# A change to a kernel

A Trainium2 kernel in raw Bass. Each change is traced through the code before it is run; then its result is given, and at the end why.

## The inputs

From the reference program:

~~~python
kernel_name = 'mk_flamingo_gated_d2_seqx_r8_8b44d5'
~~~

The reference program's inputs, by name, type and shape:

~~~text
x: float32 [8, 128, 256]
ctx_2048: float32 [8, 128, 256]
g_xattn: float32 [2]
g_ffn: float32 [2]
L0_xattn_ssm_kernel: float32 [16, 256]
L0_xattn_D: float32 [16]
L0_ffn_gate_w: float32 [32, 256]
L0_ffn_w_gate_up: float32 [32, 256, 352]
L0_ffn_w_down: float32 [32, 176, 256]
L0_ffn_ws_gate_up: float32 [256, 704]
L0_ffn_ws_down: float32 [352, 256]
L1_xattn_encoding: float32 [2, 1, 1, 256, 8]
L1_xattn_Wq: float32 [128, 128]
L1_xattn_bq: float32 [128]
L1_xattn_Wk: float32 [128, 128]
L1_xattn_bk: float32 [128]
L1_xattn_Wv: float32 [128, 128]
L1_xattn_bv: float32 [128]
L1_xattn_Wm: float32 [128, 128]
L1_xattn_bm: float32 [128]
L1_ffn_router_w: float32 [256, 8]
L1_ffn_Wa: float32 [8, 256, 128]
L1_ffn_Wb: float32 [8, 128, 256]
~~~

## The kernel

This version passes the check below. Parts that the changes do not touch are left out, as marked.

~~~python
from contextlib import ExitStack
import concourse.bass as bass
from concourse import mybir
F32 = mybir.dt.float32
BF16 = mybir.dt.bfloat16
I32 = mybir.dt.int32
U16 = mybir.dt.uint16
ALU = mybir.AluOpType
ACT = mybir.ActivationFunctionType
AX = mybir.AxisListType.X
B, S, L = 8, 128, 256
P = 128
LB = L // P
T = B * S
NH, HD = 16, 8
# ... lines 16 to 21 left out
MC, TC = 32, CAP - 32
# ... lines 23 to 28 left out
E1, TOPK1 = 8, 2
# ... lines 30 to 32 left out
UN = NH // 2
LEAD = 12
def build(nc, x, ctx_in, g_xattn, g_ffn, ssm, dskip, gate_w, wgu, wdn, wsgu, wsdn, enc,
          wq, bq, wk, bk, wv, bv, wm, bm, rw, wa, wb, out):
    es = ExitStack()
    with es:
        def sb(name, shape, dt=F32):
            return es.enter_context(nc.sbuf_tensor(name, shape, dt))
        def sem(name):
            return es.enter_context(nc.semaphore(name))
        kpad_d = nc.dram_tensor("kpad_d", [NH, P + L], F32, kind="Internal")
        rows_d = nc.dram_tensor("rows_d", [T + 1, RW0], F32, kind="Internal")
        kparts_d = nc.dram_tensor("kparts_d", [3, P, T * 2], BF16, kind="Internal")
        qparts_d = nc.dram_tensor("qparts_d", [5, P, T * 2], BF16, kind="Internal")
        X = sb("X", [P, B, L])
        XN = sb("XN", [P, B, L])
        CTX = sb("CTX", [P, B, L])
        XNT = CTX[:, :, :].rearrange("p b l -> p (b l)").rearrange("p (k t) -> p k t", k=LB)
        R1 = sb("R1", [P, 8192])
# ... lines 52 to 56 left out
        SA = sb("SA", [P, 3, T])
        WG = sb("WG", [P, 2 * NW, LB, 2 * INTER])
        WD = sb("WD", [P, 2 * NW, 2, L])
        IDF = sb("IDF", [P, P])
        IDB = sb("IDB", [P, P], BF16)
# ... lines 62 to 65 left out
        PWT = sb("PWT", [P, 2, P])
        BST = R1[0:6, 512:640]
# ... lines 68 to 71 left out
        RW = sb("RW", [P, LB, E1])
# ... lines 73 to 76 left out
        RS = sb("RS", [P, B])
# ... lines 78 to 88 left out
        PS = es.enter_context(nc.psum_tensor("PS", [P, 8, 512], F32))
        def r2(a, n, pat=None, **kw):
            v = R2[:, a:a + n]
            return v.rearrange(pat, **kw) if pat else v
# ... lines 93 to 102 left out
        KR = rope_views(SA[:, :, :].rearrange("p s n -> p (s n)")[:, 0:1024 + 768])
        EB = SA[:, 2, 0:512].rearrange("p (k f c) -> p k f c", k=LB, f=2)
        OH = r2(7632, 768 * B).bitcast(BF16).rearrange("p (b c e) -> p b c e", b=B, c=CAP)
        SGT = r2(3536, 3072, "p (u n) -> p u n", u=6)
        THS2 = r2(6608, 1024, "p (u n) -> p u n", u=2)
        THSX = XN[:, :, :].rearrange("p b l -> p (b l)").rearrange("p (u n) -> p u n", u=4)
        def tile_at(k):
            return 7632 + 896 * k if k < 7 else 3152 + 896 * (k - 7)
        def oht(k):
            return r2(tile_at(k), 512).bitcast(BF16)
        def yparts(k):
            return r2(tile_at(k) + 512, 384).bitcast(BF16).rearrange("p (s n) -> p s n", s=3)
        IOTE = R1[:, 7296:8064].bitcast(BF16).rearrange("p (c e) -> p c e", c=CAP)
        IOTT = r2(14208, 512).bitcast(U16)
        XG = r2(14720, 4 * RW0, "p (s n) -> p s n", s=4)
# ... lines 118 to 124 stand in the diff
        SPARE = [R1[:, i * (WGPAIR + WDPAIR):(i + 1) * (WGPAIR + WDPAIR)] for i in range(3)]
        def upw(n):
            p = n % NPAIR
            if p < NW:
                return WG[:, 2 * p:2 * p + 2, :, :]
            flat = (SPARE[p - NW][:, 0:WGPAIR] if p < 2 * NW else
                    SHW[:, :, :].rearrange("p k f -> p (k f)") if p == 2 * NW else CTXF[:, 0:WGPAIR])
# ... lines 132 to 140 left out
        def small(n):
            a = base[0]
            base[0] += n
            return r2(a, n)
# ... lines 145 to 147 left out
        C2 = small(512).rearrange("p (b g k) -> p b g k", b=B, g=NG)
        RK = small(64).rearrange("p (b g) -> p b g", b=B)
        SC = small(256).rearrange("p (b e) -> p b e", b=B)
        M8 = small(64).rearrange("p (b k) -> p b k", b=B)
        SS = small(256).rearrange("p (b e) -> p b e", b=B)
        EX = small(256).rearrange("p (b e) -> p b e", b=B)
# ... lines 154 to 159 stand in the diff
        SEL = small(256).rearrange("p (b e) -> p b e", b=B)
        VL = small(256)
        PKB = sb("PKB", [P, B, E0], BF16)
# ... lines 163 to 173 left out
        YR = sb("YR", [P, L])
# ... lines 175 to 180 left out
        KST = stacks(R1[:, 0:4096], (r2(8192, 2048), r2(0, 2048)))
        QST = stacks(R1[:, 4096:8192], (r2(10240, 2048), SAF[:, 0:2048]))
        QR = rope_views(WD[:, :, :, :].rearrange("p s f n -> p (s f n)"))
        PX = r2(2048, 4096, "p (s h m n) -> p s h m n", s=4, h=2, m=LB)
# ... lines 185 to 188 left out
        RO = r2(6336, 32, "p (m h) -> p m h", m=LB)
        ON = r2(6400, 256, "p (m d h) -> p m d h", m=LB, d=HD)
        OT = r2(6656, 256)
        TMP = r2(6912, 256)
        SQ = r2(7168, 256)
        OTS = r2(12288, 2048, "p (s q n) -> p s q n", s=2, q=NH // 4)
        V32 = r2(14336, 2048, "p (s m h c) -> p s m h c", s=2, m=LB, h=NH)
# ... lines 196 to 208 stand in the diff
        EQ4 = small4(64).rearrange("p (b e) -> p b e", b=B)
        PF4 = small4(64).rearrange("p (b e) -> p b e", b=B)
        EX4 = small4(64).rearrange("p (b e) -> p b e", b=B)
        C4 = small4(8)
        S4 = small4(8)
        RM4 = sb("RM4", [P, B, E1])
        CP = sb("CP", [P, B, 3, E1], BF16)
        CPT = sb("CPT", [3 * E1, T], BF16)
        SELE = sb("SELE", [3 * E1, E1, P], BF16)
        ld_ctx, ld_x, ld_ssm, ld_w, ld_enc, ld_g, ld_sh = (sem(n) for n in (
            "ld_ctx", "ld_x", "ld_ssm", "ld_w", "ld_enc", "ld_g", "ld_sh"))
        ld_up = [sem(f"ld_up{i}") for i in range(NPAIR)]
        ld_down = [sem(f"ld_down{i}") for i in range(NPAIR)]
        kpad_out, ld_tt, const_ok, kpad_ok = (sem(n) for n in ("kpad_out", "ld_tt", "const_ok", "kpad_ok"))
        cr_ok = sem("cr_ok")
        dve_step, act_step, pool_step = sem("dve_step"), sem("act_step"), sem("pool_step")
        job_pe, job_act = sem("job_pe"), sem("job_act")
        kv_ready, conv_done, z_done, ol_done = sem("kv_ready"), sem("conv_done"), sem("z_done"), sem("ol_done")
        kp_pe, kp_free, kp_parts, kp_out = sem("kp_pe"), sem("kp_free"), sem("kp_parts"), sem("kp_out")
        cast_in, cast_out, k_sum, k_rest = sem("cast_in"), sem("cast_out"), sem("k_sum"), sem("k_rest")
        enc_ok, f_ok = sem("enc_ok"), sem("f_ok")
        ln_var, ln_pow, ln_ok = sem("ln_var"), sem("ln_pow"), sem("ln_ok")
        ot_pe, ot_x = sem("ot_pe"), sem("ot_x")
        rows_out, zrow_out = sem("rows_out"), sem("zrow_out")
        xt_pe, xt_act = sem("xt_pe"), sem("xt_act")
        lg_pe, ss_ok, ex_ok, selb_ok, pos_pe = (sem(n) for n in ("lg_pe", "ss_ok", "ex_ok", "selb_ok", "pos_pe"))
        sh_pe, sh_th, sh_act, sh_bank = sem("sh_pe"), sem("sh_th"), sem("sh_act"), sem("sh_bank")
        oh_ok, oht_ok, ix_pe, ix_ok = (sem(n) for n in ("oh_ok", "oht_ok", "ix_pe", "ix_ok"))
        xg_in = [sem(f"xg_in{i}") for i in range(4)]
        xb_pe, xb_act, gu_pe, th_ok, at_ok, y_pe, y_ok = (sem(n) for n in (
            "xb_pe", "xb_act", "gu_pe", "th_ok", "at_ok", "y_pe", "y_ok"))
        as_ok, at_pe = sem("as_ok"), sem("at_pe")
        vl_ok, exn_ok, wts_out, ws_ok = sem("vl_ok"), sem("exn_ok"), sem("wts_out"), sem("ws_ok")
        ixs_ok, ixt_pe, pad_ok = sem("ixs_ok"), sem("ixt_pe"), sem("pad_ok")
        mo_pe, mo_x = sem("mo_pe"), sem("mo_x")
        qp_pe, qp_free, qp_parts = sem("qp_pe"), sem("qp_free"), sem("qp_parts")
        qp_out = [sem(f"qp_out{c}") for c in range(B // 2)]
        st_in = [sem(f"st_in{s}") for s in range(NPLACE)]
        s_pe, s_max, ms_ok, mt_pe, mr_ok = (sem(n) for n in ("s_pe", "s_max", "ms_ok", "mt_pe", "mr_ok"))
        mrow_in, st_pe, p_ok, pv_pe = (sem(n) for n in ("mrow_in", "st_pe", "p_ok", "pv_pe"))
        on_ok, ont_pe, ot_ok, wm_pe, x3_ok = (sem(n) for n in ("on_ok", "ont_pe", "ot_ok", "wm_pe", "x3_ok"))
# ... lines 250 to 255 stand in the diff
        HB = B // 2
        LN2, LN3, LN4 = 2, 2 + B // 2, 2 + B
        QC = B // 2
        RISE = 4
        EARLY = LEAD - RISE // 2
        NMAX = B * NH // 2
        QBANK = (6, 4, 0)
# ... lines 263 to 268 stand in the diff
        def column(k):
            g, t = divmod(k, 3)
            return 3 * g + 2 if t == 2 else 3 * (2 * (g % 2) + t) + g // 2
        block = es.enter_context(nc.Block())
        @block.sync
        def _(sp):
            sp.dma_start(KPAD[:, P:P + L], ssm).then_inc(ld_ssm, 16)
            sp.dma_start(DSK[:, :], dskip.rearrange("(h a) -> h a", a=1)).then_inc(ld_ssm, 16)
            sp.dma_start(CTX[:, :, :], ctx_in.rearrange("b s l -> s b l")).then_inc(ld_ctx, 16)
            sp.dma_start(X[:, :, :], x.rearrange("b s l -> s b l")).then_inc(ld_x, 16)
# ... lines 279 to 281 left out
            tap = bass.AP(tensor=kpad_d, offset=1, ap=[[1, P], [P + L, NH], [1, L]])
# ... lines 283 to 309 left out
            sp.dma_start(rows_d.ap()[1:T + 1, L:RW0].rearrange("(b s) e -> s b e", b=B), EX).then_inc(wts_out, 16)
            sp.wait_ge(sh_pe, 6)
# ... lines 312 to 324 left out
            sp.dma_start(WA, wa.rearrange("e (k p) r -> p e k r", p=P)).then_inc(ld_ab, 16)
            sp.dma_start(WB, wb.rearrange("e p n -> p e n")).then_inc(ld_ab, 16)
            def stack(b, which):
                for r in range(3):
                    rows = slice(3 * HD * r, 3 * HD * r + 3 * HD)
                    dst, src, part = (KST, kparts_d, 0) if which == "k" else (QST, qparts_d, r)
# ... lines 331 to 348 left out
            sp.wait_ge(kp_out, 16 * QC)
# ... lines 350 to 358 left out
            sp.wait_ge(mo_pe, QC)
# ... lines 360 to 367 left out
            for b in range(B):
                if b + 1 < B:
                    maxrow(b + 1)
                if b + NPLACE < B:
                    sp.wait_ge(st_pe, NH * (b + 1))
                    stack(b + NPLACE, "k")
                    sp.wait_ge(qp_out[(b + NPLACE) // 2], 32)
# ... lines 375 to 385 stand in the diff
            n = [0]
            def done(ins):
                n[0] += 1
                ins.then_inc(pool_step, 1)
                pool.wait_ge(pool_step, n[0])
            done(pool.memset(IDF[:, :], 0.0))
            done(pool.affine_select(out=IDF[:, :], in_=IDF[:, :], compare_op=ALU.not_equal, fill=1.0,
                                    base=0, pattern=[[-1, P]], channel_multiplier=1))
            pool.tensor_copy(IDB[:, :], IDF[:, :]).then_inc(const_ok, 1)
            pool.memset(MH[:, :], -0.5).then_inc(const_ok, 1)
            rk = [0]
            def root(a, z):
# ... lines 398 to 400 left out
                r, v, t = RSB[:, a:z], RSA[:, a:z], RS[:, a:z]
# ... lines 402 to 405 left out
                pool.tensor_tensor(t, t, r, ALU.mult).then_inc(ln_pow, 1)
                pool.wait_ge(ln_pow, rk[0])
            root(0, HB)
            root(HB, B)
            def kpart(c, s):
# ... lines 411 to 413 left out
                dst = KR["a"] if s == 0 else KR["parts"][:, 2, :]
# ... lines 415 to 462 left out
            done(pool.memset(SELE[:, :, :], 0.0))
            for s in range(3):
                done(pool.affine_select(out=SELE[:, :, :], in_=SELE[:, :, :], compare_op=ALU.not_equal,
                                        fill=1.0, base=-s * E1, pattern=[[-1, E1], [0, P]],
                                        channel_multiplier=1))
            for c in range(QC):
                root(2 * c, 2 * c + 2)
            pool.wait_ge(job_act, 12)
            pool.iota(IOTE, [[1, CAP], [0, E0]], base=0, channel_multiplier=0,
                      allow_small_or_imprecise_dtypes=True).then_inc(const_ok, 1)
# ... lines 473 to 478 stand in the diff
            pool.wait_ge(zrow_out, 16)
            for k in range(KT0):
                if k >= 4:
                    pool.wait_ge(xb_pe, k - 3)
                    pool.wait_ge(ws_ok, k - 3)
# ... lines 484 to 494 stand in the diff
                for m in range(LB):
                    ins = pool.tensor_copy(V32[:, b % 2, m, :, 0:HD + 1], V9[:, m, b, :, :])
# ... lines 497 to 506 left out
            for b in range(B):
                pool.wait_ge(tmp_ok, b + 1)
                pool.tensor_tensor(X[:, b, :], X[:, b, :], TMP, ALU.add).then_inc(x3_ok, 1)
# ... lines 510 to 516 stand in the diff
        def _(act):
            act.dma_start(GR[:, 0:2], g_xattn.partition_broadcast(P)).then_inc(ld_g, 16)
# ... lines 519 to 525 left out
            act.dma_start(RW[:, :, :], rw.rearrange("(k p) e -> p k e", p=P)).then_inc(ld_w, 16)
            jn = [0]
            def job(dst, src):
                act.wait_ge(job_pe, jn[0] + 1)
                act.activation(dst, src, ACT.Copy).then_inc(job_act, 1)
                jn[0] += 1
            def bank(i, w=512):
                return PS[:, i, 0:w]
            def cast(parts, a, c, s, q):
# ... lines 535 to 540 left out
                act.activation(parts[:, s, :], a, ACT.Copy).then_inc(cast_out, 1)
            for g in range(4):
                job(KT[:, 4 * g:4 * g + 4, :].rearrange("p k c -> p (k c)"), bank(g % 2))
            half = "(a t s) -> a t s"
            for i, v in enumerate((bk, bq)):
                act.dma_start(BST[2 * i:2 * i + 1, :], v.rearrange("(a n) -> a n", a=1)).then_inc(ld_w, 16)
                src = v.rearrange(half, t=2, s=NH)
                dst = BST[2 * i + 1:2 * i + 2, :].rearrange("p (a t s) -> p a t s", t=2, s=NH)
# ... lines 549 to 563 left out
            for i, w in enumerate((0, 2)):
                src = WT[:, w, :].rearrange("p (a t s) -> p a t s", t=2, s=NH)
                dst = PWT[:, i, :].rearrange("p (a t s) -> p a t s", t=2, s=NH)
                for t in range(2):
                    act.activation(dst[:, :, t, :], src[:, :, 1 - t, :], ACT.Copy).then_inc(f_ok, 1)
# ... lines 569 to 571 left out
            for c in range(QC):
                act.wait_ge(xt_pe, c + 1)
                act.activation(XNT[:, :, c * 256:c * 256 + 256], bank(6 + c % 2).rearrange("p (k n) -> p k n", k=LB),
                               ACT.Copy).then_inc(xt_act, 1)
            def shared(u):
                act.wait_ge(sh_pe, u + 1)
                if u == 0:
                    act.wait_ge(kp_out, 16 * QC)
# ... lines 580 to 586 left out
                act.activation(SA[0:m, f, n2 * 512:n2 * 512 + 512], PS[0:m, b0 + 1, :], ACT.Copy).then_inc(sh_bank, 1)
                act.wait_ge(act_step, u + 2)
                act.activation(ths(u)[0:m, :], ths(u)[0:m, :], ACT.Copy, bias=1.0).then_inc(sh_th, 1)
            shared(0)
            act.wait_ge(ss_ok, 1)
            act.activation(EX, SS, ACT.Exp).then_inc(ex_ok, 1)
            for u in range(1, 4):
                shared(u)
            def xbcopy(k):
# ... lines 596 to 599 left out
                if t < 2:
                    act.activation(XB[:, t, :, :], PS[:, 7, 0:256], ACT.Copy).then_inc(xb_act, 1)
                    return
                act.wait_ge(pad_ok, 1)
                src = PS[:, 7, 0:256].rearrange("p (q v c) -> p q v c", v=2, c=TC)
                for v in range(2):
                    dst = XBZ[:, v, :, :].rearrange("p k (j w c) -> p (k j) w c", w=2, c=TC)
# ... lines 607 to 613 left out
            def atcopy(k):
# ... lines 615 to 622 left out
                act.wait_ge(pad_ok, 2)
                src = PS[0:HI, 6, 0:256].rearrange("p (q v c) -> p q v c", v=2, c=TC)
                for v in range(2):
                    dst = ATZ[:, v, :, :].rearrange("p f (j w c) -> p (f j) w c", w=2, c=TC)
# ... lines 627 to 641 left out
            def exps(H):
# ... lines 643 to 646 left out
                act.activation(PX[:, G % 4, H % 2].rearrange("p m n -> p (m n)"), PS[:, H % 2, :], ACT.Exp,
                               scale=sc).then_inc(p_ok, 1)
            def heads4(Q):
                b, q = divmod(Q, NH // 4)
# ... lines 651 to 653 left out
                act.activation(OTS[:, b % 2, q, :], PS[:, 6, 0:L], ACT.Copy).then_inc(ots_ok, 1)
            def turned(b):
# ... lines 656 to 658 left out
                act.activation(OT, PS[:, 7, 0:L], ACT.Copy).then_inc(ot_ok, 1)
            def gated(b):
                act.wait_ge(wm_pe, b + 1)
                if b >= 1:
                    act.wait_ge(x3_ok, b)
                act.activation(TMP, PS[:, 7, L:2 * L], ACT.Identity, bias=BMG[:, 0:1], scale=TGT[:, 1:2])\
# ... lines 665 to 675 stand in the diff
                    exps(2 * (b * UN + g) + 1)
                    if b == 0 and g in (5, 7):
                        cast(QR["parts"], QR["a"], QC - 1, (g - 5) // 2, True)
                    if g % 2 == 1 and b * UN + g >= 3:
                        heads4((b * UN + g) // 2 - 1)
                    if b >= 1 and g == 5:
                        turned(b - 1)
                    if b >= 1 and g == 6:
# ... lines 684 to 714 stand in the diff
            jn = [0]
            def job(parts):
# ... lines 717 to 723 left out
            def turn(src, off, idn=IDF, m=P):
# ... lines 725 to 727 left out
            for g in range(4):
                lb, b0 = divmod(4 * g, B)
                job([turn(CR[:, b0 + i, lb, :], i * P) for i in range(4)])
            for g in (0, 2, 1, 3):
                lb, b0 = divmod(4 * g, B)
                pe.wait_ge(ln_ok, 1 + b0 // HB)
# ... lines 734 to 788 left out
            pe.wait_ge(kp_free, QC)
            pe.wait_ge(job_act, NJ)
            for c in range(QC):
                pe.wait_ge(ln_ok, LN2 + c + 1)
                if c >= 2:
                    pe.wait_ge(xt_act, c - 1)
# ... lines 795 to 799 left out
                if c >= 1:
                    pe.wait_ge(xt_act, c)
                    logits0(c - 1)
            pe.wait_ge(xt_act, QC)
            logits0(QC - 1).then_inc(lg_pe, 1)
            pe.wait_ge(ld_sh, 48)
            pe.wait_ge(ot_x, 4)
            def shared(u):
# ... lines 808 to 816 left out
                last.then_inc(sh_pe, 1)
# ... lines 818 to 829 left out
            for b in range(B):
                pe.wait_ge(oh_ok, b + 1)
# ... lines 832 to 905 left out
            def combine(k, b):
                for s in range(3):
                    last = pe.matmul(place(b), oht(k)[:, b * P:b * P + P], yparts(k)[:, s, :], start=False, stop=True,
                                     skip_group_check=True)
# ... lines 910 to 948 left out
            def smax(M):
# ... lines 950 to 952 left out
                if M == 1:
                    pe.wait_ge(mo_x, QC)
                if g == 0:
                    pe.wait_ge(st_in[b % NPLACE], 16 * 6 * (b // NPLACE + 1) + 16)
                if M >= 2:
                    pe.wait_ge(s_max, M - 1)
# ... lines 959 to 966 left out
            def maxturn(b):
# ... lines 968 to 970 left out
                elif b == 1:
                    pe.wait_ge(qp_free, QC + 1)
# ... lines 973 to 987 left out
            while early:
                smax(early.pop(0))
                if early and early[0] == 2:
                    pe.wait_ge(ln_ok, LN3 + QC - 1)
# ... lines 992 to 994 left out
            def scores(H):
# ... lines 996 to 998 left out
                if H == 0:
                    pe.wait_ge(qp_free, QC - 1)
                if H >= 2:
                    pe.wait_ge(p_ok, H - 1)
# ... lines 1003 to 1009 left out
            def values(Q, m):
                b, q = divmod(Q, NH // 4)
                if m == 0:
                    pe.wait_ge(p_ok, 4 * Q + 4)
# ... lines 1014 to 1017 left out
                for j in range(4):
                    last = pe.matmul(PS[32 * j:32 * j + 32, 6, 0:L], V32[:, b % 2, m, 4 * q + j, :],
# ... lines 1020 to 1022 left out
            def back(b, n):
                pe.wait_ge(ots_ok, (NH // 4) * (b + 1))
                if n == 1:
# ... lines 1026 to 1031 stand in the diff
                    pe.wait_ge(mr_ok, 2)
                for q in range(NH // 4):
                    last = pe.transpose(PS[:, 7, q * P:q * P + P], OTS[:, b % 2, q, n * P:n * P + P], IDF[:, :])
                last.then_inc(on_pe, 1)
            def outturn(b):
                pe.wait_ge(on_ok, 2 * b + 2)
                if b + 2 < B:
                    pe.wait_ge(mr_ok, b + 3)
                for n in range(LB):
                    last = pe.transpose(PS[:, 7, n * P:n * P + P], ON[:, n].rearrange("p d h -> p (d h)"), IDF[:, :])
                last.then_inc(ont_pe, 1)
            def project(b):
                pe.wait_ge(ot_ok, b + 1)
                for j in range(4):
                    last = pe.matmul(PS[32 * j:32 * j + 32, 7, 256:512], WT[:, 3, 32 * j:32 * j + 32], OT, start=True, stop=True)
                last.then_inc(wm_pe, 1)
            def xturn(b):
# ... lines 1049 to 1055 stand in the diff
                if i == 0:
                    pe.wait_ge(ln_ok, LN4)
                    pe.wait_ge(mr_ok, 1)
                else:
                    pe.wait_ge(qp_free, QC)
# ... lines 1061 to 1066 stand in the diff
                    scores(2 * G)
                    if q:
                        smax(q.pop(0))
# ... lines 1070 to 1072 left out
                    if G < RISE // 2:
                        smax(q.pop(0))
                    if b == 0 and g in (2, 3):
                        qlast(g - 2)
                    if g == NH - LEAD and b + 1 < B:
# ... lines 1078 to 1083 stand in the diff
                        if g == 3:
                            back(b - 1, 1)
                        if g == 5:
# ... lines 1087 to 1158 stand in the diff
            n = [0]
            def done(ins):
                n[0] += 1
                ins.then_inc(dve_step, 1)
                dve.wait_ge(dve_step, n[0])
            def bc(v, shape, axis):
                return v.unsqueeze(axis).to_broadcast(shape)
            lk = [0]
            def stats(bs):
                for b in bs:
                    ins = dve.bn_stats(STT[:, b, :], X[:, b, :])
                done(ins)
                for b in bs:
                    ins = dve.bn_aggr(MV[:, b, :], STT[:, b, :])
                done(ins)
                dve.tensor_scalar(RSA[:, bs[0]:bs[-1] + 1], MV[:, bs[0]:bs[-1] + 1, 1], EPS, None, ALU.add)\
                    .then_inc(ln_var, 1)
            def apply(bs):
                lk[0] += 1
                dve.wait_ge(ln_pow, lk[0])
                for b in bs:
                    ins = dve.tensor_scalar(XN[:, b, :], X[:, b, :], MV[:, b, 0:1], RS[:, b:b + 1],
                                            ALU.subtract, ALU.mult)
                ins.then_inc(ln_ok, 1)
# ... lines 1183 to 1201 left out
            def rope(c, R, bias, sem_pe, sem_free, sem_parts, cast0, b0):
# ... lines 1203 to 1212 left out
                def add_up():
                    dve.wait_ge(sem_free, c + 1)
                    dve.tensor_tensor(R["a"], R["a"], R["b"], ALU.add)\
                        .then_inc(cast_in if cast0 >= QC else k_sum, 1)
# ... lines 1217 to 1266 left out
            dve.wait_ge(lg_pe, 1)
# ... lines 1268 to 1284 left out
            dve.tensor_tensor(SS, SC, bc(M8[:, :, 0], sh3, 2), ALU.subtract).then_inc(ss_ok, 1)
# ... lines 1286 to 1300 left out
            dve.tensor_tensor(EX, EX, bc(SE, sh3, 2), ALU.mult).then_inc(exn_ok, 1)
# ... lines 1302 to 1309 left out
            for b in range(B):
                dve.tensor_tensor(OH[:, b, 0:CAP, :], bc(PKB[:, b, :], [P, CAP, E0], 1), IOTE, ALU.is_equal)\
                    .then_inc(oh_ok, 1)
# ... lines 1313 to 1326 left out
            def shared(u):
                n2, f = divmod(u, 3)
                m = SHF[f][1]
                dst = SA[0:m, f, n2 * 512:n2 * 512 + 512]
                dve.wait_ge(sh_th, u + 1)
                done(dve.tensor_tensor(SGT[0:m, u, :], SGT[0:m, u, :], ths(u)[0:m, :], ALU.mult))
                dve.tensor_tensor(dst, dst, SGT[0:m, u, :], ALU.mult).then_inc(sh_act, 1)
# ... lines 1334 to 1377 left out
            def rowmax(M):
                dve.wait_ge(s_pe, M + 1)
                bk = 4 - 2 * (M % 2)
                dve.tensor_reduce(MX[:, 2 * (M % UN):2 * (M % UN) + 2, :].rearrange("p h m -> p (h m)"),
                                  PS[:, bk:bk + 2, :].rearrange("p a n -> p (a n)")
                                  .rearrange("p (m n) -> p m n", n=L), AX, ALU.max).then_inc(s_max, 1)
            def maxparts(b):
                dve.wait_ge(s_max, UN * (b + 1))
                if b >= 1:
                    dve.wait_ge(ms_ok, b)
                if b >= 1:
                    dve.wait_ge(mt_pe, b)
                m = MX[:, :, :].rearrange("p h m -> p (h m)")
                done(dve.tensor_scalar(MS[:, 0, :], m, -1.0, None, ALU.mult))
                done(dve.scalar_tensor_tensor(out=MXR[:, :], in0=m, scalar=-1.0, in1=MS[:, 0, :], op0=ALU.mult,
                                              op1=ALU.subtract))
                done(dve.tensor_copy(MS[:, 1, :], MXR[:, :]))
                dve.tensor_tensor(MS[:, 2, :], MXR[:, :], MS[:, 1, :], ALU.subtract).then_inc(ms_ok, 1)
            def maxcopy(b):
                dve.wait_ge(mt_pe, b + 1)
                if b >= 1:
                    dve.wait_ge(mrow_in, 48 * b)
                dve.tensor_copy(MR[0:96, :], PS[0:96, 7, 0:64].bitcast(BF16)).then_inc(mr_ok, 1)
# ... lines 1401 to 1410 left out
            for g in range(1, QC - 1):
                steps = qrope(g - 1)
# ... lines 1413 to 1418 left out
            steps = qrope(QC - 2)
# ... lines 1420 to 1428 left out
            def normal(b, m):
                dve.wait_ge(on_pe, 2 * b + m + 1)
                if b >= 1 and m == 0:
                    dve.wait_ge(ont_pe, b)
                o = PS[:, 7, :].rearrange("p (h c) -> p h c", h=NH)
                done(dve.reciprocal(RO[:, m, :], o[:, :, HD]))
                dve.tensor_tensor(ON[:, m], o[:, :, 0:HD].rearrange("p h d -> p d h"),
                                  bc(RO[:, m, :], [P, HD, NH], 1), ALU.mult).then_inc(on_ok, 1)
            q = list(range(EARLY, NMAX))
            def asknorm(c):
                dve.wait_ge(nq_ok, HB * (c + 1))
                dve.tensor_scalar(RSA[:, c * HB:c * HB + HB], NQ[:, c * HB:c * HB + HB], 1e-24, None, ALU.max)\
                    .then_inc(ln_var, 1)
            last2 = range(B - 2, B)
            def qlast(i):
                dve.wait_ge(qp_pe, QC + i)
                if i == 0:
                    dve.wait_ge(qp_parts, QC - 1)
                dve.scalar_tensor_tensor(out=two(QR["b" if i else "a"]), in0=two(PS[:, 7, :]),
                                         scalar=BT[:, 2 + i:3 + i], in1=bc(FQ[:, i, :], [P, 2, L], 1),
                                         op0=ALU.add, op1=ALU.mult).then_inc(qp_free, 1)
            def qlastsum():
                dve.wait_ge(qp_free, QC + 1)
# ... lines 1452 to 1492 stand in the diff
                    dve.tensor_tensor(eq, lg, bc(m8[:, :, TOPK1 - 1], s8, 2), ALU.is_equal)
                    done(dve.tensor_tensor(gt, lg, bc(m8[:, :, TOPK1 - 1], s8, 2), ALU.is_gt))
                    dve.tensor_tensor(lg, lg, bc(m8[:, :, 0], s8, 2), ALU.subtract).then_inc(ss4_ok, 1)
                def second():
                    done(dve.tensor_reduce(c4, gt, AX, ALU.add))
                    done(dve.tensor_scalar(c4, c4, -1.0, float(TOPK1), ALU.mult, ALU.add))
                    done(dve.tensor_tensor_scan(pf.rearrange(fl), rm.rearrange(fl), eq.rearrange(fl), 0.0,
                                                ALU.mult, ALU.add))
                    done(dve.tensor_tensor(pf, pf, bc(c4, s8, 2), ALU.is_le))
                    done(dve.tensor_tensor(eq, eq, pf, ALU.mult))
                    done(dve.tensor_tensor(gt, gt, eq, ALU.add))
                def third():
                    dve.wait_ge(ex4_ok, c + 1)
                    done(dve.tensor_tensor(ex, ex, gt, ALU.mult))
                    done(dve.tensor_reduce(s4, ex, AX, ALU.add))
                    done(dve.reciprocal(s4, s4))
                    done(dve.tensor_tensor(ex, ex, bc(s4, s8, 2), ALU.mult))
                    done(dve.tensor_copy(cp[:, :, 0, :], ex))
                    done(dve.tensor_tensor(ex, ex, cp[:, :, 0, :], ALU.subtract))
# ... lines 1512 to 1544 stand in the diff
                    for g in range(2):
                        v = X[:, 4 * c + 2 * g:4 * c + 2 * g + 2, :].rearrange("p b l -> p (b l)")
                        dve.scalar_tensor_tensor(out=v, in0=PS[:, 2 * c + g, :], scalar=TGT[:, 3:4], in1=v,
                                                 op0=ALU.mult, op1=ALU.add).then_inc(o_ok, 1)
# ... lines 1549 to 1570 left out
~~~

## The check

Each version is built for the chip and then run in the instruction-level simulator with its race detector on. The run must end, and the outputs must be finite and agree with the reference within bounds. A version can fail by a data race, a semaphore race, a deadlock, NaN or inf, wrong values, a read of memory that it has not written, or a refusal by the build. The simulator fills memory that was never written with NaN and refuses most reads of bytes that still belong to an earlier tile.

## Change 1, to the kernel above

~~~diff
--- before.py
+++ after.py
@@ -118,7 +118,6 @@
         XB = r2(15872, 512, "p (s k n) -> p s k n", s=2, k=LB)
         CTXF = CTX[:, :, :].rearrange("p b l -> p (b l)")
         XNF = XN[:, :, :].rearrange("p b l -> p (b l)")
-        XBZ = CTXF[:, 1408:1920].rearrange("p (v k n) -> p v k n", v=2, k=LB)
         ATZ = R1[0:HI, 7296:7808].rearrange("p (v f n) -> p v f n", v=2, f=2)
         WGPAIR = 2 * LB * 2 * INTER
         WDPAIR = 2 * 2 * L
@@ -154,6 +153,7 @@
         GTR = small(256).rearrange("p (b e) -> p b e", b=B)
         EQ = small(256).rearrange("p (b e) -> p b e", b=B)
         PF = small(256).rearrange("p (b e) -> p b e", b=B)
+        XBZ = C2[:, :, :, :].rearrange("p b g k -> p (b g k)").rearrange("p (v k n) -> p v k n", v=2, k=LB)
         IXS = C1[0:96, :, :, :].rearrange("p b g k -> p (b g k)")
         CNT = small(8)
         SE = small(8)
@@ -196,13 +196,13 @@
         WGF = WG[:, :, :, :].rearrange("p s k f -> p (s k f)")
         WA = WGF[:, 0:2048].rearrange("p (e k r) -> p e k r", e=E1, k=LB)
         WB = WGF[:, 2048:4096].rearrange("p (e n) -> p e n", e=E1)
-        CB = r2(12288, 1024, "p (s n) -> p s n", s=2)
-        AE = r2(13312, 1024, "p (s n) -> p s n", s=2)
-        b4 = [14592]
+        CB = R1[:, 0:1024].rearrange("p (s n) -> p s n", s=2)
+        AE = R1[:, 1024:2048].rearrange("p (s n) -> p s n", s=2)
+        b4 = [2048]
         def small4(n):
             a = b4[0]
             b4[0] += n
-            return r2(a, n)
+            return R1[:, a:a + n]
         LG4 = small4(64).rearrange("p (b e) -> p b e", b=B)
         M84 = small4(64).rearrange("p (b e) -> p b e", b=B)
         GT4 = small4(64).rearrange("p (b e) -> p b e", b=B)
@@ -250,6 +250,7 @@
         ots_ok, on_pe, tmp_ok, v32_ok, nq_ok, bmg_ok = (sem(n) for n in (
             "ots_ok", "on_pe", "tmp_ok", "v32_ok", "nq_ok", "bmg_ok"))
         ld_ab, c_ok, ct_pe, ct_ok = (sem(n) for n in ("ld_ab", "c_ok", "ct_pe", "ct_ok"))
+        lgr_ok = sem("lgr_ok")
         ss4_ok, ex4_ok = sem("ss4_ok"), sem("ex4_ok")
         cb_pe, cb_ok, a_pe, ae_ok, o_pe, o_ok, out_dma = (sem(n) for n in (
             "cb_pe", "cb_ok", "a_pe", "ae_ok", "o_pe", "o_ok", "out_dma"))
@@ -263,6 +264,10 @@
         SHB = (4, 2, 4, 2, 2, 2)
         SHFREE = (0, 0, 1, 2, 4, 5)
         NJ = 16
+        def logit_bank(c):
+            return PS[:, 6 if c else 7, 256:256 + HB * E1]
+        def weight_bank(u):
+            return (2 if u < E1 else 6) + u % 2
         def experts(k):
             g, t = divmod(k, 3)
             return [8 * g + 4 * t + j for j in range(4)]
@@ -375,11 +380,11 @@
                     stack(b + NPLACE, "q")
                 if b == 0:
                     qout(QC - 1)
-            for c in range(2):
-                sp.wait_ge(o_ok, 2 * c + 2)
-                sp.dma_start(out.rearrange("b s l -> s b l")[:, 4 * c:4 * c + 4, :], X[:, 4 * c:4 * c + 4, :])\
+            for g in range(QC):
+                sp.wait_ge(o_ok, g + 1)
+                sp.dma_start(out.rearrange("b s l -> s b l")[:, 2 * g:2 * g + 2, :], X[:, 2 * g:2 * g + 2, :])\
                   .then_inc(out_dma, 16)
-            sp.wait_ge(out_dma, 32)
+            sp.wait_ge(out_dma, 16 * QC)
             sp.wait_ge(zrow_out, 16)
         @block.gpsimd
         def _(pool):
@@ -473,6 +478,10 @@
             pool.wait_ge(ot_pe, 4)
             pool.iota(IOTT, [[1, T]], base=1, channel_multiplier=0,
                       allow_small_or_imprecise_dtypes=True).then_inc(const_ok, 1)
+            pool.wait_ge(ss_ok, 1)
+            pool.memset(XBZ, 0.0).then_inc(pad_ok, 1)
+            pool.wait_ge(oh_ok, B)
+            pool.memset(ATZ, 0.0).then_inc(pad_ok, 1)
             pool.wait_ge(ix_ok, 1)
             pool.wait_ge(rows_out, 16)
             pool.wait_ge(wts_out, 16)
@@ -484,11 +493,6 @@
                 pool.indirect_dma_start(XG[:, k % 4, :], None, rows_d.ap(),
                                         bass.IndirectOffsetOnAxis(ap=IX[:, column(k):column(k) + 1], axis=0))\
                     .then_inc(xg_in[k % 4], 16)
-                if k == 2:
-                    pool.wait_ge(sh_pe, 6)
-                    pool.memset(XBZ, 0.0).then_inc(pad_ok, 1)
-                    pool.wait_ge(oh_ok, B)
-                    pool.memset(ATZ, 0.0).then_inc(pad_ok, 1)
             def padded(b):
                 if b >= 2:
                     pool.wait_ge(pv_pe, (NH // 4) * (b - 1))
@@ -510,7 +514,7 @@
                 if b + 2 < B:
                     padded(b + 2)
                 root(b, b + 1)
-                if b == B - 3:
+                if b == B - 4:
                     root(0, HB)
             root(HB, B)
         @block.scalar
@@ -665,11 +669,24 @@
                     .then_inc(tmp_ok, 1)
             def xturned(b):
                 act.wait_ge(xt_pe, 4 + b + 1)
-                act.activation(XNT[:, :, b * P:b * P + P], PS[:, 3 if b == B - 1 else 7, 0:L].rearrange("p (k t) -> p k t", k=LB), ACT.Copy)\
+                act.activation(XNT[:, :, b * P:b * P + P], PS[:, 6 if b == B - 1 else 7, 0:L].rearrange("p (k t) -> p k t", k=LB), ACT.Copy)\
                     .then_inc(xt_act, 1)
                 if b >= 1:
                     act.wait_ge(nq_ok, b)
                 act.activation(SQ, XN[:, b, :], ACT.Square, accum_out=NQ[:, b:b + 1]).then_inc(nq_ok, 1)
+            def ex4(c):
+                act.wait_ge(ss4_ok, c + 1)
+                act.activation(EX4[:, c * HB:c * HB + HB, :], LG4[:, c * HB:c * HB + HB, :], ACT.Exp)\
+                    .then_inc(ex4_ok, 1)
+            def ctturned(c):
+                act.wait_ge(ct_pe, c + 1)
+                act.activation(CPT[:, c * 512:c * 512 + 512], PS[0:24, 7 if c else 3, :].bitcast(BF16)[:, c * 512:c * 512 + 512],
+                               ACT.Copy).then_inc(ct_ok, 1)
+            def weightcopy(u):
+                act.wait_ge(cb_pe, u + 1)
+                if u >= 2:
+                    act.wait_ge(ae_ok, u - 1)
+                act.activation(CB[:, u % 2, :], bank(weight_bank(u)), ACT.Copy).then_inc(cb_ok, 1)
             for b in range(B):
                 for g in range(UN):
                     exps(2 * (b * UN + g))
@@ -684,31 +701,27 @@
                         gated(b - 1)
                     if b >= 2 and g == 7:
                         xturned(b - 2)
-            def ex4(c):
-                act.wait_ge(ss4_ok, c + 1)
-                act.activation(EX4[:, c * HB:c * HB + HB, :], LG4[:, c * HB:c * HB + HB, :], ACT.Exp)\
-                    .then_inc(ex4_ok, 1)
-            def ctturned(c):
-                act.wait_ge(ct_pe, c + 1)
-                act.activation(CPT[:, c * 512:c * 512 + 512], PS[0:24, 3, :].bitcast(BF16)[:, c * 512:c * 512 + 512],
-                               ACT.Copy).then_inc(ct_ok, 1)
+                    if b == B - 2 and g == 4:
+                        ex4(0)
+                    if b == B - 2 and g == 7:
+                        ctturned(0)
+                    if b == B - 1 and g in (2, 4):
+                        weightcopy((g - 2) // 2)
             heads4(B * NH // 4 - 1)
-            ex4(0)
+            weightcopy(2)
+            weightcopy(3)
             turned(B - 1)
+            weightcopy(4)
             gated(B - 1)
-            ctturned(0)
             xturned(B - 2)
-            for u in range(2 * E1):
-                act.wait_ge(cb_pe, u + 1)
-                if u >= 2:
-                    act.wait_ge(ae_ok, u - 1)
-                act.activation(CB[:, u % 2, :], bank(6 + u % 2), ACT.Copy).then_inc(cb_ok, 1)
-                if u == 2:
-                    xturned(B - 1)
-                if u == 3:
-                    ex4(1)
-                if u == 6:
-                    ctturned(1)
+            weightcopy(5)
+            weightcopy(6)
+            xturned(B - 1)
+            weightcopy(7)
+            ex4(1)
+            ctturned(1)
+            for u in range(E1, 2 * E1):
+                weightcopy(u)
         @block.tensor
         def _(pe):
             pe.wait_ge(const_ok, 1)
@@ -1026,6 +1039,8 @@
                     pe.wait_ge(on_ok, 2 * b + 1)
                 elif b >= 2:
                     pe.wait_ge(xt_act, 4 + b - 1)
+                    if b == B - 3:
+                        pe.wait_ge(lgr_ok, 1)
                 elif b == 1:
                     pe.wait_ge(tmp_ok, 1)
                 else:
@@ -1049,7 +1064,7 @@
                 pe.wait_ge(ln_ok, LN4 + b + 1)
                 pe.wait_ge(tmp_ok, min(b + 2, B))
                 for k in range(LB):
-                    last = pe.transpose(PS[:, 3 if b == B - 1 else 7, k * P:k * P + P], XN[:, b, k * P:k * P + P], IDF[:, :])
+                    last = pe.transpose(PS[:, 6 if b == B - 1 else 7, k * P:k * P + P], XN[:, b, k * P:k * P + P], IDF[:, :])
                 last.then_inc(xt_pe, 1)
             q = list(range(EARLY, NMAX))
             def qlast(i):
@@ -1061,6 +1076,53 @@
                 rhs = XN[:, B - 2:B, :].rearrange("p b n -> p (b n)")
                 pe.matmul(PS[:, 7, :], PWT[:, 1, :] if i else WT[:, 2, :], rhs, start=True, stop=True)\
                     .then_inc(qp_pe, 1)
+            def logits(c):
+                pe.wait_ge(xt_act, 4 + HB * (c + 1))
+                for b in range(c * HB, c * HB + HB):
+                    pe.wait_ge(xt_act, 4 + b + 1)
+                    for k in range(LB):
+                        last = pe.matmul(logit_bank(c)[:, (b - c * HB) * E1:(b - c * HB + 1) * E1], XNT[:, k, b * P:b * P + P], RW[:, k, :],
+                                         start=(k == 0), stop=(k == 1))
+                last.then_inc(lg_pe, 1)
+            def ctturn(c):
+                pe.wait_ge(c_ok, c + 1)
+                if c == 0:
+                    pe.wait_ge(s_max, NMAX)
+                dst = PS[0:3 * E1, 7 if c else 3, :].bitcast(BF16)
+                for b in range(c * HB, c * HB + HB):
+                    last = pe.transpose(dst[:, b * P:b * P + P], CP[:, b].rearrange("p s e -> p (s e)"), IDB[:, :])
+                last.then_inc(ct_pe, 1)
+            def inner(u):
+                c, e = divmod(u, E1)
+                if u == 0:
+                    pe.wait_ge(s_max, NMAX)
+                    pe.wait_ge(ld_ab, 32)
+                if u == E1:
+                    pe.wait_ge(xt_act, 4 + B)
+                if u >= 2:
+                    pe.wait_ge(ae_ok, u - 1)
+                for k in range(LB):
+                    last = pe.matmul(PS[:, 4 + u % 2, :], WA[:, e, k, :], XNT[:, k, c * 512:c * 512 + 512],
+                                     start=(k == 0), stop=(k == 1))
+                last.then_inc(a_pe, 1)
+            def weights(u):
+                c, e = divmod(u, E1)
+                if e == 0:
+                    pe.wait_ge(ct_ok, c + 1)
+                if u >= 2:
+                    pe.wait_ge(cb_ok, u - 1)
+                pe.matmul(PS[:, weight_bank(u), :], SELE[:, e, :], CPT[:, c * 512:c * 512 + 512], start=True,
+                          stop=True).then_inc(cb_pe, 1)
+            def outer(u):
+                c, e = divmod(u, E1)
+                if u == 0:
+                    pe.wait_ge(p_ok, B * NH)
+                pe.wait_ge(ae_ok, u + 1)
+                for t in range(4):
+                    last = pe.matmul(PS[:, 2 * c + t // 2, (t % 2) * L:(t % 2) * L + L],
+                                     AE[:, u % 2, t * P:t * P + P], WB[:, e, :],
+                                     start=(e == 0 and t % 2 == 0), stop=True, skip_group_check=True)
+                last.then_inc(o_pe, 1)
             for b in range(B):
                 for g in range(UN):
                     G = b * UN + g
@@ -1078,6 +1140,13 @@
                         maxturn(b + 1)
                     if g == 7 and b >= 2:
                         xturn(b - 2)
+                    if b == B - 2 and g == 1:
+                        logits(0)
+                    if b == B - 2 and g == 6:
+                        ctturn(0)
+                    if b == B - 1 and g in (0, 2):
+                        inner(g // 2)
+                        weights(g // 2)
                     if b >= 1:
                         if g == 2:
                             back(b - 1, 0)
@@ -1087,72 +1156,31 @@
                             outturn(b - 1)
                         if g == 6:
                             project(b - 1)
-            def logits(c):
-                for b in range(c * HB, c * HB + HB):
-                    pe.wait_ge(xt_act, 4 + b + 1)
-                    for k in range(LB):
-                        last = pe.matmul(PS[:, 2, b * E1:b * E1 + E1], XNT[:, k, b * P:b * P + P], RW[:, k, :],
-                                         start=(k == 0), stop=(k == 1))
-                last.then_inc(lg_pe, 1)
-            def ctturn(c):
-                pe.wait_ge(c_ok, c + 1)
-                if c == 1:
-                    pe.wait_ge(xt_act, 4 + B)
-                dst = PS[0:3 * E1, 3, :].bitcast(BF16)
-                for b in range(c * HB, c * HB + HB):
-                    last = pe.transpose(dst[:, b * P:b * P + P], CP[:, b].rearrange("p s e -> p (s e)"), IDB[:, :])
-                last.then_inc(ct_pe, 1)
-            def inner(u):
-                c, e = divmod(u, E1)
-                if u >= 2:
-                    pe.wait_ge(ae_ok, u - 1)
-                for k in range(LB):
-                    last = pe.matmul(PS[:, 4 + u % 2, :], WA[:, e, k, :], XNT[:, k, c * 512:c * 512 + 512],
-                                     start=(k == 0), stop=(k == 1))
-                last.then_inc(a_pe, 1)
-            def weights(u):
-                c, e = divmod(u, E1)
-                if e == 0:
-                    pe.wait_ge(ct_ok, c + 1)
-                if u == 1:
-                    pe.wait_ge(xt_act, 4 + B - 1)
-                if u >= 2:
-                    pe.wait_ge(cb_ok, u - 1)
-                pe.matmul(PS[:, 6 + u % 2, :], SELE[:, e, :], CPT[:, c * 512:c * 512 + 512], start=True,
-                          stop=True).then_inc(cb_pe, 1)
             values(B * NH // 4 - 1, 0)
             values(B * NH // 4 - 1, 1)
-            pe.wait_ge(p_ok, B * NH)
-            pe.wait_ge(s_max, NMAX)
-            logits(0)
-            back(B - 1, 0)
-            pe.wait_ge(ld_ab, 32)
-            inner(0)
-            back(B - 1, 1)
-            inner(1)
-            outturn(B - 1)
-            project(B - 1)
-            ctturn(0)
-            xturn(B - 2)
-            weights(0)
-            weights(1)
             for u in range(2 * E1):
-                c, e = divmod(u, E1)
-                pe.wait_ge(ae_ok, u + 1)
-                for t in range(4):
-                    last = pe.matmul(PS[:, 2 * c + t // 2, (t % 2) * L:(t % 2) * L + L],
-                                     AE[:, u % 2, t * P:t * P + P], WB[:, e, :],
-                                     start=(e == 0 and t % 2 == 0), stop=True, skip_group_check=True)
-                last.then_inc(o_pe, 1)
-                if u == 1:
-                    pe.wait_ge(ct_ok, 1)
-                    xturn(B - 1)
+                outer(u)
+                if u < 2:
+                    back(B - 1, u)
                 if u == 2:
+                    outturn(B - 1)
+                if u == 3:
+                    project(B - 1)
+                    xturn(B - 2)
+                if u == 5:
                     logits(1)
-                if u == 5:
-                    ctturn(1)
                 if u + 2 < 2 * E1:
                     inner(u + 2)
+                if u == 4:
+                    weights(u + 2)
+                    xturn(B - 1)
+                elif u == 6:
+                    continue
+                elif u == 7:
+                    ctturn(1)
+                    weights(8)
+                    weights(9)
+                elif u + 2 < 2 * E1:
                     weights(u + 2)
         @block.vector
         def _(dve):
@@ -1452,41 +1480,18 @@
                 dve.tensor_tensor(QR["a"], QR["a"], QR["b"], ALU.add).then_inc(cast_in, 1)
             late = [lambda: (dve.wait_ge(mo_x, QC), stats(last2)), lambda: apply(last2), lambda: qlast(0),
                     lambda: qlast(1), qlastsum, lambda: None, qrope(QC - 1)[2], lambda: None, qrope(QC - 1)[3]]
-            for b in range(B):
-                for g in range(UN):
-                    if b >= 2 and g == 0:
-                        dve.wait_ge(x3_ok, b - 1)
-                        stats([b - 2])
-                    if g == NH - LEAD and b + 1 < B:
-                        maxparts(b + 1)
-                    for _ in range(2 if b * UN + g < RISE // 2 else 1):
-                        if q:
-                            rowmax(q.pop(0))
-                    if late:
-                        late.pop(0)()
-                    if g == NH - LEAD and b + 1 < B:
-                        maxcopy(b + 1)
-                    if b >= 2 and g == 1:
-                        apply([b - 2])
-                    if b == B - 1 and g == 2:
-                        asknorm(0)
-                    if b >= 1:
-                        if g == 2:
-                            normal(b - 1, 0)
-                        if g == 3:
-                            normal(b - 1, 1)
             def route(c):
                 half = slice(c * HB, c * HB + HB)
                 lg, m8, gt, eq, pf, ex = (v[:, half, :] for v in (LG4, M84, GT4, EQ4, PF4, EX4))
                 c4, s4, cp, rm = C4[:, half], S4[:, half], CP[:, half], RM4[:, half, :]
                 s8 = [P, HB, E1]
                 def first():
-                    if c == 1:
-                        lk[0] += 1
-                        dve.wait_ge(ln_pow, lk[0])
+                    lk[0] += 1
+                    dve.wait_ge(ln_pow, lk[0])
                     dve.wait_ge(lg_pe, 2 + c)
-                    done(dve.tensor_tensor(lg, PS[:, 2, c * HB * E1:(c + 1) * HB * E1]
-                                           .rearrange("p (b e) -> p b e", b=HB), bc(RS[:, half], s8, 2), ALU.mult))
+                    dve.tensor_tensor(lg, logit_bank(c).rearrange("p (b e) -> p b e", b=HB), bc(RS[:, half], s8, 2),
+                                      ALU.mult).then_inc(lgr_ok, 1)
+                    dve.wait_ge(lgr_ok, c + 1)
                     for b in range(HB):
                         ins = dve.max(m8[:, b, :], lg[:, b, :])
                     done(ins)
@@ -1512,33 +1517,59 @@
                     done(dve.tensor_copy(cp[:, :, 1, :], ex))
                     dve.tensor_tensor(cp[:, :, 2, :], ex, cp[:, :, 1, :], ALU.subtract).then_inc(c_ok, 1)
                 return [first, second, third]
-            lk[0] += 1
-            dve.wait_ge(ln_pow, lk[0])
-            dve.wait_ge(x3_ok, B - 1)
-            stats([B - 2])
-            apply([B - 2])
-            steps = route(0)
-            steps.pop(0)()
-            normal(B - 1, 0)
-            steps.pop(0)()
-            normal(B - 1, 1)
-            steps.pop(0)()
-            dve.wait_ge(x3_ok, B)
-            stats([B - 1])
-            for u in range(2 * E1):
+            def gatemul(u):
                 dve.wait_ge(cb_ok, u + 1)
                 dve.wait_ge(a_pe, u + 1)
                 if u >= 2:
                     dve.wait_ge(o_pe, u - 1)
                 dve.tensor_tensor(AE[:, u % 2, :], PS[:, 4 + u % 2, :], CB[:, u % 2, :], ALU.mult)\
                     .then_inc(ae_ok, 1)
-                if u == 0:
+            route0 = route(0)
+            for b in range(B):
+                for g in range(UN):
+                    if b >= 2 and g == 0:
+                        dve.wait_ge(x3_ok, b - 1)
+                        stats([b - 2])
+                        if b == B - 2:
+                            asknorm(0)
+                    if g == NH - LEAD and b + 1 < B:
+                        maxparts(b + 1)
+                    for _ in range(2 if b * UN + g < RISE // 2 else 1):
+                        if q:
+                            rowmax(q.pop(0))
+                    if late:
+                        late.pop(0)()
+                    if g == NH - LEAD and b + 1 < B:
+                        maxcopy(b + 1)
+                    if b >= 2 and g == 1:
+                        apply([b - 2])
+                    if b == B - 2 and g in (2, 4, 5):
+                        route0.pop(0)()
+                    if b >= 1:
+                        if g == 2:
+                            normal(b - 1, 0)
+                        if g == 3:
+                            normal(b - 1, 1)
+                    if b == B - 1 and g in (5, 6):
+                        gatemul(g - 5)
+            dve.wait_ge(x3_ok, B - 1)
+            stats([B - 2])
+            apply([B - 2])
+            normal(B - 1, 0)
+            for u in range(2, 2 * E1):
+                gatemul(u)
+                if u == 2:
+                    normal(B - 1, 1)
+                if u == 4:
+                    dve.wait_ge(x3_ok, B)
+                    stats([B - 1])
+                if u == 5:
                     apply([B - 1])
-                if u == 2:
+                if u == 6:
                     asknorm(1)
-                    steps = route(1)
-                if 3 <= u < 6:
-                    steps.pop(0)()
+                if u == 7:
+                    for step in route(1):
+                        step()
                 if u % E1 == E1 - 1:
                     c = u // E1
                     dve.wait_ge(o_pe, E1 * (c + 1))
~~~

### Trace

1. Hunks in order.
 - XBZ moves from CTXF[1408:1920] to the C2 scratch.
 - CB, AE and the small4 buffers move from R2 to R1[0:1024], R1[1024:2048] and R1[2048:].
 - `lgr_ok`, `logit_bank` (bank 7 or 6, columns 256:288) and `weight_bank` (2/3, then 6/7) appear.
 - Output is stored in four pieces.
 - Pool clears XBZ and ATZ before the gathers, without the `sh_pe` wait. `root(0, HB)` moves to b == 4.
 - ACT: `ex4(0)`, `ctturned(0)` and weightcopy 0 and 1 move into the loop, and the tail is reordered. xturned(7) reads bank 6.
 - PE: an `lgr_ok` wait in back(5,0). logits(0), ctturn(0), inner and weights 0 and 1 move into the loop, with a new tail.
 - DVE: asknorm(0) moves earlier in the loop, route(0) and gatemul 0 and 1 move into the loop, with a new tail.

2. XBZ shape. C2 has 512 words per partition, viewed as v=2, k=2, n=128. It fits, and a Pool memset of SBUF is legal. Are C2's values still live? Pool waits `ss_ok` 1, and DVE increments it after SC and M8 are final. Lines 1286 to 1309 are left out and could still read C2, but the printed post-SS work uses EX, SE and PKB.

3. XBZ lifetime. KST's last place is `r2(0, 2048)`. The small scratch seems to lie low in R2, because `tile_at(7)` is 3152. Could a stack DMA overwrite XBZ while expert tiles run? The sync lines 331-348 and 350-358 are left out. The printed part shows `sp.wait_ge(mo_pe, QC)` and then more hidden lines, so the place-3 load may sit on either side. This stays open, and no printed line shows a clash.

4. ATZ. It overlaps IOTE at R1[7296:]. The memset waits `oh_ok` B, which is the last read of IOTE. Dropping `sh_pe` 6 matters only if shared work uses these words, but IOTE already held them up to that point. Is there a new Pool cycle? OH needs IOTE, issued before the wait, and no gather. PE's index work waits for every `oh_ok`, so Pool's later `ix_ok` wait already implied it. Closed.

5. R1 reuse. KST has R1[0:4096] plus two areas of 2048 words, so four places of 2048 if split evenly (`stacks` is left out). Batches 4 and 5 are then the last in R1[0:4096]. Route(0) first writes LG4 (R1[2048:2112]) at b=6, g=2, after `lg_pe` 2. That increment is on PE after all of batch 5's scores and smax. Matmuls complete in program order (the Trainium skill, "TensorE: Matmul & The Clock Gate"). CB is written after `cb_pe` 1 and AE after `a_pe` 1, both at b=7. The loads stop at b + NPLACE < B. These writes are ordered.

6. ln counters. DVE `ln_var` order is now stats 0..4, asknorm(0), stats 5, 6, 7, asknorm(1). Pool's order is root 0..4, root(0,4), root 5, 6, 7, root(4,8). They match. DVE consumes apply 4 at b=6 g=1, route(0) at g=2, apply 5 at b=7 g=1, then apply 6, apply 7 and route(1). `lk` matches too. RS[0:4] is not rewritten afterwards.

7. Does asknorm(0) block at b=6 g=0? It needs `nq_ok` 4, from xturned(3) at ACT b=5 g=7. That needs PE xturn(3) at G=47, with `ln_ok` 14 from apply 3 at DVE b=5 g=1. With EARLY=10, smax at G handles M=G+12. PE at G=47 issues M=59 and needs `s_max` 58, which DVE has already given. No cycle.

8. logits(0), b=6 g=1. It waits `xt_act` 8 and writes bank 7 columns 256:288. ACT's last read there, gated(4), and its xturned(3) read both precede `xt_act` 8. DVE reads at g=2 and increments `lgr_ok`. back(5,0) is the next bank-7 write and waits `lgr_ok` 1. DVE's rowmax(62) before it needs smax(62), issued by PE before back. Each 8-column group finishes before the next start clears bits. Closed.

9. route(0) chain. `ss4_ok` comes at DVE g=2, ex4(0) at ACT g=4, the third step at DVE g=5, ctturn(0) at PE g=6 and ctturned(0) at ACT g=7. Bank 3: M=63 falls at G=51 (b=6, g=3), and ctturn waits `s_max` 64. weights(0) and (1) use banks 2 and 3 after `ct_ok` 1, so ACT's read of bank 3 is done. inner(0) and (1) use banks 4 and 5 after `s_max` 64. Their first product reads WA after `ld_ab` 32. SELE reaches PE through Pool's later `ln_pow`, then DVE's `ln_ok`.

10. outer(0) writes banks 0 and 1. It waits `p_ok` 128, all exps, so no score read remains. start at t=0 clears the bank's bits, t=1 overwrites, and later experts add. That agrees with the zero-region rule of the Trainium skill, "PSUM — Partial Sum Buffer".

11. Tail by hand for cycles.
 - PE: outer(0) (`ae_ok` 1, DVE b=7 g=5), back(7,0) (`ots_ok` 32, `xt_act` 10), inner/weights 2, outer 1, back(7,1) (`on_ok` 15), inner/weights 3.
 - DVE: apply 6, normal(7,0), gatemul(2) with `cb_ok` 3 and `o_pe` 1, normal(7,1), gatemul(3).
 - ACT: heads4(31), copies 2 and 3, then turned(7), which needs outturn after outer(2) with `ae_ok` 3. All are available.
 - PE outer(3) needs `ae_ok` 4. project needs `ot_ok` 8. xturn(6) needs `tmp_ok` 8, from gated(7) after copy 4, and weights(4) was issued before. `ln_ok` 17 is from apply 6.
 - ACT xturned(6) and copy 5 follow. gatemul(5) then apply 7 gives `ln_ok` 18 for xturn(7), issued after weights(6).
 - logits(1) needs `xt_act` 12, and xturned(7) comes after copy 6. `nq_ok` 8 lets asknorm(1) go, then gatemul(7) and route(1).
 No cycle.

12. The u=6 and u=7 branches. At u=6 inner(8) runs and `continue` skips only weights(8). At u=7: outer(7), inner(9), ctturn(1), weights 8 and 9. ctturn(1) waits `c_ok` 2. DVE finishes route(1) before it waits `o_pe` 8. ACT: copy 7, ex4(1), ctturned(1), copy 8. Each weight copy appears once.

13. Banks 6 and 7 late. xturn(7) writes bank 6 after `tmp_ok` 8, which follows heads4(31)'s read on ACT. logits(1) uses bank 6 after the `xt_act` 12 read. weights(8) overwrites after `ct_ok` 2, which follows DVE's logit read. ctturn(1) in bank 7 follows xturned(6), and weights(9) follows ctturned(1). outer(8) starts banks 2 and 3 after weights(9)'s `cb_ok` 8. Its AE and CB slots keep the u-1 waits. No bank is touched by two engines unordered.

14. Stores. `o_ok` g+1 goes with X batches 2g and 2g+1, as DVE writes them in the same order. The final wait of 64 equals four times 16.

15. Weighing. Every new ordering in the printed lines holds. The riskiest new access is XBZ in C2, whose start is closed by `ss_ok` and whose end rests on unseen stack loads. The logit read in bank 7 is closed by `lgr_ok` in back(5,0). The forecast is a pass, with a race over XBZ as the remaining risk.

Verdict before the run: it passes the check (chance of passing: 77 in 100).

### Result

The version passed the check. It also gave the right result on a Trainium2 chip.

## Why change 1 passed

A near version failed with a data race:

~~~text
PsumBankConflict: PSUM bank conflict (core 0): Activation READ(PS) and the earlier PE WRITE(PS) both use PSUM bank 6, partitions 0-31, and nothing orders them: the earlier instruction is PE instruction #3374 and engine Activation is only synchronized with PE instructions through #3364.
Prior Instruction I-5502 :  PE Matmult out=[dt.float32@PS_set+3344:[[4096, 128], [1, 8]]] in=[dt.float32@RW_set+8:[[16, 128], [1, 8]], dt.float32@CTX_set+1792:[[2048, 128], [1, 128]]] start_tensor_calc=False stop_tensor_calc=True tile_size=(128, 128) tile_position=(0, 0) 
[cut]
~~~

From that version to this one:

~~~diff
--- before.py
+++ after.py
@@ -1078,4 +1078,5 @@
                     .then_inc(qp_pe, 1)
             def logits(c):
+                pe.wait_ge(xt_act, 4 + HB * (c + 1))
                 for b in range(c * HB, c * HB + HB):
                     pe.wait_ge(xt_act, 4 + b + 1)
~~~

PSUM bank 6 is the tight place. `xturn(B - 1)` puts the last transposes there, ACT's `xturned(B - 1)` reads them, and `logits(1)`, issued after `outer(5)`, writes columns 256:288 of the same bank through `logit_bank(1)`. Disjoint columns do not help: the Trainium skill, "PSUM — Partial Sum Buffer", says two engines in one bank and quadrant at once collide.

The line that orders them is `pe.wait_ge(xt_act, 4 + HB * (c + 1))`. For c = 1 it asks for 12, which ACT reaches only when its copy of batch 7 is complete, before the first logit matmul.

The near version lacks only that line. Its loop waits for 9, 10, 11 and 12, so the matmuls of batches 4, 5 and 6 may run during the read. The message names one: PS+3344 is 6 × 512 + 272, the third batch's columns in bank 6, and CTX+1792 is 1024 + 768, batch 6 with k = 1. That matmul had waited for only 11. The ACT READ is therefore likely `xturned(B - 1)`, and #3364 likely the last transpose of `xturn(B - 1)`: four `outer(5)` matmuls and six logit matmuls give #3374.

The trace in hindsight. The forecast was right. Step 13 decided it: it puts `logits(1)` in bank 6 after the `xt_act` 12 read, and step 11 names the same value. Neither step says that the up-front wait supplies this, while the per-batch waits start at 9; step 15 ranks XBZ and `lgr_ok` higher instead.



Steps 2, 3 and 5 rested on left-out lines: later readers of C2, the stack loads over XBZ, and the layout made by `stacks`. The pass settles these doubts for the checker, and the right result on the chip agrees.

To carry over. When logits and a transpose are moved into one PSUM bank, check that the first matmul, not only the last batch's, waits for the other engine's read of that bank; per-batch data waits may leave the earlier matmuls unordered even at disjoint columns.
